# A change to a kernel

A Trainium2 kernel in raw Bass. Each change is traced through the code before it is run; then its result is given, and at the end why.

## The inputs

From the reference program:

~~~python
kernel_name = 'mk_adaln_d1_jaxref_r8_82b8c5'
_drawn_inputs = setup_inputs
def setup_inputs(seed: int=0):
    np.random.seed(seed)
    _w = jnp.asarray
    def _L0_attn_setup():
        import jax, jax.numpy as jnp
        import numpy as np
        NUM_HEADS = 16
        HEAD_DIM = 64
        NEG_INF = -1000000000.0
        def rotary_embedding(x, seq_len, head_dim):
            positions = jnp.arange(seq_len)
            dim_pairs = jnp.arange(0, head_dim, 2)
            freqs = 1.0 / 10000.0 ** (dim_pairs / head_dim)
            angles = positions[:, None] * freqs[None, :]
            cos = jnp.cos(angles)[:, None, :]
            sin = jnp.sin(angles)[:, None, :]
            x1 = x[..., ::2]
            x2 = x[..., 1::2]
            out1 = x1 * cos - x2 * sin
            out2 = x1 * sin + x2 * cos
            return jnp.stack([out1, out2], axis=-1).reshape(x.shape)
        key = jax.random.key(seed)
        k1, k2, k3 = jax.random.split(key, 3)
        batch, seq_len, embed_dim = (2, 256, 128)
        x = jax.random.normal(k1, (batch, seq_len, embed_dim), dtype=jnp.float32)
        W_qkv = jax.random.normal(k2, (embed_dim, 3 * NUM_HEADS * HEAD_DIM), dtype=jnp.float32) * 0.02
        W_out = jax.random.normal(k3, (NUM_HEADS * HEAD_DIM, embed_dim), dtype=jnp.float32) * 0.02
        return {'x': x, 'W_qkv': W_qkv, 'W_out': W_out}
    _L0_attn_in = _L0_attn_setup()
    def _L0_ffn_setup():
        import jax, jax.numpy as jnp
        import numpy as np
        B, S, H, E, K, I = (4, 256, 128, 8, 2, 512)
        GATE_EPS = 1e-06
        LN_EPS = 1e-05
        key = jax.random.key(seed)
        k0, k1, k2, k3 = jax.random.split(key, 4)
        x = jax.random.normal(k0, (B, S, H), jnp.float32)
        gate_w = jax.random.normal(k1, (E, H), jnp.float32) * np.float32(np.sqrt(2.0 / (H + E)))
        expert_bias = jnp.zeros((E,), jnp.float32)
        w_up = jax.random.normal(k2, (E, I, H), jnp.float32) * np.float32(np.sqrt(2.0 / (H + I)))
        w_down = jax.random.normal(k3, (E, H, I), jnp.float32) * np.float32(np.sqrt(2.0 / (H + I)))
        return {'x': x, 'gate_w': gate_w, 'expert_bias': expert_bias, 'w_up': w_up, 'w_down': w_down}
    _L0_ffn_in = _L0_ffn_setup()
    _L0_c = _w((lambda *s: np.random.randn(*s).astype(np.float32) * 0.05)(8, 128))
    _L0_wmod = _w((lambda *s: np.random.randn(*s).astype(np.float32) * 0.05)(128, 6 * 128) * 128 ** (-0.5))
    _d = {'L0_attn_x': _L0_attn_in['x'], 'L0_attn_W_qkv': _L0_attn_in['W_qkv'], 'L0_attn_W_out': _L0_attn_in['W_out'], 'L0_ffn_gate_w': _L0_ffn_in['gate_w'], 'L0_ffn_expert_bias': _L0_ffn_in['expert_bias'], 'L0_ffn_w_up': _L0_ffn_in['w_up'], 'L0_ffn_w_down': _L0_ffn_in['w_down'], 'L0_c': _L0_c, 'L0_wmod': _L0_wmod}
    _x0 = _d['L0_attn_x']
    _d['L0_attn_x'] = jax.random.normal(jax.random.fold_in(jax.random.key(seed), 1), (8, 512, 128), dtype=_x0.dtype)
    del _x0
    return _d
def setup_inputs(seed=0):
    import zlib
    import numpy as np
    out = dict(_drawn_inputs(seed))
    spreads = {'L0_ffn_expert_bias': (0.0, 0.1)}
    factors = {'L0_attn_W_qkv': 5.764, 'L0_attn_W_out': 6.161}
    for name, (base, spread) in spreads.items():
        noise = np.random.default_rng([zlib.crc32(name.encode()), seed]).standard_normal(out[name].shape)
        drawn = base * np.exp(spread * noise) if base else spread * noise
        out[name] = jnp.asarray(drawn.astype(out[name].dtype))
    for name, factor in factors.items():
        out[name] = (out[name] * factor).astype(out[name].dtype)
    return out
~~~

## The kernel

This version passes the check below. Parts that the changes do not touch are left out, as marked.

~~~python
from contextlib import ExitStack
import concourse.bass as bass
from concourse import mybir
F32 = mybir.dt.float32
F32R = mybir.dt.float32r
BF16 = mybir.dt.bfloat16
ACT = mybir.ActivationFunctionType
ALU = mybir.AluOpType
AX = mybir.AxisListType
P = 128
B, S, E = 8, 512, 128
NT = B * S // P
TB = S // P
NH, HD = 16, 64
HP = NH // 2
STEPS = B * HP
NX, I = 8, 512
IC = I // P
GATE_EPS, LN_EPS = 1e-6, 1e-5
MASKED = -1e30
UNITS = [(j, i) for i in (3, 0, 2, 1) for j in (0, 1)]
NU = len(UNITS)
def wait(engine, semaphore, value):
    if not isinstance(value, int) or value > 0:
        engine.wait_ge(semaphore, value)
def in_pairs(engine, count, body):
    body(0, 0)
    body(1, 1)
    with engine.Fori(1, count // 2) as i:
        body(2 * i, 0)
        body(2 * i + 1, 1)
def adaln_kernel(nc, x_in, w_qkv, w_out, gate_w, expert_bias, w_up, w_down, c_t, w_mod,
                 cos_in, sin_in, ident_in, mask_in, rank_in, out):
    ctx = ExitStack()
    with ctx:
        def sem(name):
            return ctx.enter_context(nc.semaphore(name))
        def sb(scope, name, shape, dt=F32):
            return scope.enter_context(nc.sbuf_tensor(name, shape, dt))
        ps = ctx.enter_context(nc.psum_tensor("ps", [P, 8, 512], F32))
        x_all = sb(ctx, "x_all", [P, NT, E])
        acc = sb(ctx, "acc", [P, NT, E])
        h_hi = sb(ctx, "h_hi", [P, NT * P], F32R)
        h_lo = sb(ctx, "h_lo", [P, NT * P], F32R)
        mod = sb(ctx, "mod", [P, B, 4, E])
        ident = sb(ctx, "ident", [P, P])
# ... lines 47 to 54 stand in the diff
        tmp = sb(ctx, "tmp", [P, 4, NT])
        def finish_stats(v, done, st, mean_, rstd_, root, t, n0, s_var, s_root):
            k = [n0]
            def step(ins):
                ins.then_inc(done, 1)
                k[0] = k[0] + 1
                wait(v, done, k[0])
            s0, s1, s2 = t
            step(v.tensor_tensor(s0, st[:, :, 1], st[:, :, 4], op=ALU.add))
            step(v.tensor_tensor(s1, st[:, :, 1], st[:, :, 4], op=ALU.subtract))
            step(v.tensor_scalar(mean_, s0, 0.5, None, ALU.mult))
            step(v.tensor_tensor(s1, s1, s1, op=ALU.mult))
            step(v.tensor_tensor(s2, st[:, :, 2], st[:, :, 5], op=ALU.add))
            step(v.tensor_scalar(s1, s1, 0.25, LN_EPS, ALU.mult, ALU.add))
            v.scalar_tensor_tensor(out=s1, in0=s2, scalar=1.0 / E, in1=s1, op0=ALU.mult,
                                   op1=ALU.add).then_inc(s_var, 1)
            return k, step
        def finish_root(v, step, root, rstd_, t):
            s0, s1, s2 = t
            step(v.reciprocal(rstd_, root))
            step(v.tensor_tensor(s0, rstd_, rstd_, op=ALU.mult))
            step(v.tensor_tensor(s0, s0, s1, op=ALU.mult))
            step(v.tensor_scalar(s0, s0, -0.5, 1.5, ALU.mult, ALU.add))
            step(v.tensor_tensor(rstd_, rstd_, s0, op=ALU.mult))
        att = ctx.enter_context(ExitStack())
        wq_hi = sb(att, "wq_hi", [P, HP * 384], F32R)
        wq_lo = sb(att, "wq_lo", [P, HP * 384], F32R)
        wo = sb(att, "wo", [P, HP * E])
        cos = sb(att, "cos", [P, TB, 256])
        sin = sb(att, "sin", [P, TB, 256])
        ident_b = sb(att, "ident_b", [P, P], BF16)
        mask_b = sb(att, "mask_b", [P, P], BF16)
        with ExitStack() as ph:
            wq_f = sb(ph, "wq_f", [P, HP * 384])
            mask_f = sb(ph, "mask_f", [P, P])
            mod1 = sb(ph, "mod1", [P, B, 2, E])
            ct = sb(ph, "ct", [P, 3, B])
# ... lines 92 to 96 left out
            d_x, d_w, d_c, d_k, s_rep, s_c, s_mm, s_mod, s_mod2, s_st, s_dve, s_var, s_root = (
                sem("a_" + n) for n in ("d_x", "d_w", "d_c", "d_k", "rep", "c", "mm", "mod", "mod2", "st",
                                        "dve", "var", "root"))
            s_xh, s_mul, s_hn, s_tr, s_hi, s_lo, s_whi, s_wlo, s_zero, s_sq, s_mr = (
                sem("a_" + n) for n in ("xh", "mul", "hn", "tr", "hi", "lo", "whi", "wlo", "zero", "sq", "mr"))
            with nc.Block() as block:
                @block.sync
                def _(e):
# ... lines 105 to 111 left out
                def _(e):
                    e.memset(acc[:], 0.0).then_inc(s_zero, 1)
                    wait(e, s_mod, 4)
                    def batch(b, par):
                        wait(e, s_xh, b + 1)
                        e.tensor_tensor(xh[:, par], xh[:, par],
                                        mod1[:, bass.ds(b, 1), 1:2, :].rearrange("p a c f -> p (a c) f")
                                        .to_broadcast([P, TB, E]), op=ALU.mult).then_inc(s_mul, 1)
                        wait(e, s_mul, b + 1)
                        wait(e, s_tr, b - 1)
                        e.tensor_tensor(hn[:, par], xh[:, par],
                                        mod1[:, bass.ds(b, 1), 0:1, :].rearrange("p a c f -> p (a c) f")
                                        .to_broadcast([P, TB, E]), op=ALU.add).then_inc(s_hn, 1)
                    in_pairs(e, B, batch)
                    wait(e, s_whi, 1)
                    e.tensor_tensor(wq_lo[:], wq_f[:], wq_hi[:], op=ALU.subtract).then_inc(s_wlo, 1)
                @block.scalar
                def _(e):
# ... lines 130 to 132 left out
                    e.dma_start(cos[:].rearrange("p t f -> p (t f)"), cos_in).then_inc(d_k, 16)
                    e.dma_start(sin[:].rearrange("p t f -> p (t f)"), sin_in).then_inc(d_k, 16)
                    e.dma_start(wo[:].rearrange("p (h f) -> p h f", h=HP),
# ... lines 136 to 142 left out
                    e.copy(wq_hi[:], wq_f[:]).then_inc(s_whi, 1)
                    wait(e, s_var, 1)
                    e.activation(tmp[:, 3, :], tmp[:, 1, :], ACT.Sqrt).then_inc(s_root, 1)
                    def batch(b, par):
                        wait(e, s_tr, b + 1)
                        e.copy(h_hi[:, bass.ds(b * S, S)], ps[:, par, :]).then_inc(s_hi, 1)
                    in_pairs(e, B, batch)
                @block.tensor
                def _(e):
                    wait(e, s_rep, 1)
                    for b in range(B):
                        mm = e.matmul(ps[:, b, :], crep[:, b, :], wm[:, 0:512], start=True, stop=True)
                        mm.then_inc(s_mm, 1)
                    for b in range(B):
                        wait(e, s_mod2, 1 if b < B // 2 else 2)
                        mm = e.matmul(ps[:, b, 0:256], crep[:, b, :], wm[:, 512:768], start=True, stop=True)
                        mm.then_inc(s_mm, 1)
                    wait(e, d_k, 16 * 8)
                    wait(e, s_mod, 6)
                    def batch(b, par):
                        wait(e, s_hn, b + 1)
                        wait(e, s_lo, b - 1)
                        for t in range(TB):
                            mm = e.transpose(ps[:, par, t * P:(t + 1) * P], hn[:, par, t, :], ident[:])
                        mm.then_inc(s_tr, 1)
                    in_pairs(e, B, batch)
                @block.vector
                def _(e):
                    k = [0]
                    def step(ins):
                        ins.then_inc(s_dve, 1)
                        k[0] += 1
                        wait(e, s_dve, k[0])
                    wait(e, s_c, 1)
                    step(e.tensor_scalar(ct[:, 1, :], ct[:, 1, :], 1.0, None, ALU.add))
                    step(e.reciprocal(ct[:, 2, :], ct[:, 1, :]))
                    step(e.tensor_tensor(ct[:, 1, :], ct[:, 0, :], ct[:, 2, :], op=ALU.mult))
                    e.tensor_copy(crep[:], ct[:, 1, :].unsqueeze(2).to_broadcast([P, B, P])).then_inc(s_rep, 1)
                    wait(e, d_x, 64)
                    for n in range(NT):
                        e.bn_stats(stats[:, n, :], x_all[:, n, :]).then_inc(s_st, 1)
                    wait(e, s_st, NT)
# ... lines 185 to 188 left out
                    for half in range(2):
                        b0 = half * B // 2
                        src = ps[:, b0:b0 + B // 2, :].rearrange("p b (k f) -> p b k f", k=4)
                        e.tensor_copy(mod1[:, b0:b0 + B // 2, 0, :], src[:, :, 0, :]).then_inc(s_mod, 1)
                        e.tensor_scalar(mod1[:, b0:b0 + B // 2, 1, :], src[:, :, 1, :], 1.0, None,
                                        ALU.add).then_inc(s_mod, 1)
                        step(e.tensor_copy(mod[:, b0:b0 + B // 2, 0, :], src[:, :, 2, :]))
                        e.tensor_copy(mod[:, b0:b0 + B // 2, 1, :], src[:, :, 3, :]).then_inc(s_mod2, 1)
                    wait(e, s_mm, 2 * B)
                    src = ps[:, :, :].rearrange("p b (k f) -> p b k f", k=4)
                    e.tensor_scalar(mod[:, :, 2, :], src[:, :, 0, :], 1.0, None, ALU.add).then_inc(s_mod, 1)
                    e.tensor_copy(mod[:, :, 3, :], src[:, :, 1, :]).then_inc(s_mod, 1)
                    wait(e, s_root, 1)
                    finish_root(e, step, tmp[:, 3, :], rstd[:], t3)
                    def batch(b, par):
                        wait(e, s_hn, b - 1)
                        for t in range(TB):
                            ts = e.tensor_scalar(xh[:, par, t, :],
                                                 x_all[:, bass.ds(b * TB + t, 1), :].rearrange("p a f -> p (a f)"),
                                                 mean[:, bass.ds(b * TB + t, 1)], rstd[:, bass.ds(b * TB + t, 1)],
                                                 ALU.subtract, ALU.mult)
                        ts.then_inc(s_xh, 1)
                        wait(e, s_hi, b + 1)
                        e.tensor_tensor(h_lo[:, bass.ds(b * S, S)], ps[:, par, :], h_hi[:, bass.ds(b * S, S)],
                                        op=ALU.subtract).then_inc(s_lo, 1)
                    in_pairs(e, B, batch)
                    wait(e, s_mod, 6)
                    for g, m in enumerate((0, 3)):
                        src = mod[:, :, m, :]
                        step(e.tensor_scalar(gt[:, 0], src, 0.0, 2.0, ALU.is_ge, ALU.mult))
                        step(e.tensor_scalar(gt[:, 0], gt[:, 0], -1.0, None, ALU.add))
                        step(e.scalar_tensor_tensor(out=gt[:, 1], in0=src, scalar=-1.0, in1=src,
                                                    op0=ALU.mult, op1=ALU.max))
                        step(e.scalar_tensor_tensor(out=src, in0=gt[:, 1], scalar=0.25, in1=gt[:, 0],
                                                    op0=ALU.max, op1=ALU.mult))
                    wait(e, d_k, 16 * 8)
                    step(e.tensor_copy(ident_b[:], ident[:]))
# ... lines 226 to 235 stand in the diff
            probt = [sb(ph, f"probt{p}", [P, 2, TB, S]) for p in range(2)]
            nmax = sb(ph, "nmax", [P, 2, NU])
            den = sb(ph, "den", [P, 2, NU])
# ... lines 239 to 256 stand in the diff
                    wait(e, s_hb, 32 * (n + 2))
                if t < 2:
# ... lines 259 to 289 stand in the diff
                g = NU * n + u
                if u == 0:
                    wait(e, v_lo, 2 * n + 2)
                wait(e, a_exp, g - 1)
                j, i = UNITS[u]
                w = width(u)
                o = ps[:, bank_s + u % 2, 0:w]
                rows = slice(j * HD, (j + 1) * HD)
                cols = slice(i * P, (i + 1) * P)
                e.matmul(o, qt[par][0][rows, cols], kt[par][0][rows, 0:w], start=True, stop=False)
                e.matmul(o, qt[par][1][rows, cols], kt[par][0][rows, 0:w], start=False, stop=False)
                e.matmul(o, qt[par][0][rows, cols], kt[par][1][rows, 0:w], start=False, stop=False)
# ... lines 302 to 310 stand in the diff
                mm.then_inc(p_pt, 1)
# ... lines 312 to 324 stand in the diff
                    mm = e.transpose(ps[:, bank_r, i * P:(i + 1) * P],
                                     rrep[:, i, :, :].rearrange("p j f -> p (j f)"), ident[:])
                mm.then_inc(p_r, 1)
            def pe_out(e, n):
                wait(e, v_ot, n + 1)
                for t in range(TB):
# ... lines 331 to 372 stand in the diff
                wait(e, v_max, g + 1)
                wait(e, p_pt, g - 3)
                if u == 0:
                    wait(e, v_rden, n - 1)
# ... lines 377 to 427 stand in the diff
                e.reciprocal(rden[:], den[:, par, :]).then_inc(v_rden, 1)
# ... lines 429 to 490 stand in the diff
                    def load(m, par):
# ... lines 492 to 518 stand in the diff
            WH = NX * I // 2
            wtmp = sb(ph, "wtmp", [P, 2, WH])
            xh = sb(ph, "xh3", [P, 2, TB, E])
            hn = sb(ph, "hn3", [P, 2, TB, E])
            ht = sb(ph, "ht3", [P, 2, S])
            t1 = sb(ph, "t1", [P, 2, TB, E])
            r8 = sb(ph, "r8", [P, 4, NT, NX])
            r1 = sb(ph, "r1", [P, 4, NT])
            (d_w, s_t1, s_x1, s_st, s_dve, s_var, s_root, s_xh, s_mul, s_hn, s_keep, s_tr, s_ht, s_hi, s_lo,
             s_lg, s_lgs, s_whi, s_wlo, s_e) = (
                sem("c_" + n) for n in ("dw", "t1", "x1", "st", "dve", "var", "root", "xh", "mul", "hn", "keep",
                                        "tr", "ht", "hi", "lo", "lg", "lgs", "whi", "wlo", "e"))
            with nc.Block() as block:
                @block.sync
                def _(e):
                    for q in range(4):
                        wait(e, d_w, 16 * q)
                        wait(e, s_wlo, q - 1)
                        e.dma_start(wtmp[:, q % 2, :], (w_up, w_down)[q // 2][:, q % 2 * WH:(q % 2 + 1) * WH])\
                            .then_inc(d_w, 16)
                @block.gpsimd
                def _(e):
                    for q in range(4):
                        wait(e, s_whi, q + 1)
                        cols = slice(q % 2 * WH, (q % 2 + 1) * WH)
                        e.tensor_tensor((wu, wd)[q // 2][1][:, cols], wtmp[:, q % 2, :],
                                        (wu, wd)[q // 2][0][:, cols], op=ALU.subtract).then_inc(s_wlo, 1)
                    def batch(b, par):
                        rows = bass.ds(b * TB, TB)
                        wait(e, s_x1, b - 1)
                        e.tensor_tensor(t1[:, par], acc[:, rows, :],
                                        mod[:, bass.ds(b, 1), 0:1, :].rearrange("p a c f -> p (a c) f")
                                        .to_broadcast([P, TB, E]), op=ALU.mult).then_inc(s_t1, 1)
                    in_pairs(e, B, batch)
                    def batch(b, par):
                        wait(e, s_xh, b + 1)
                        e.tensor_tensor(xh[:, par], xh[:, par],
                                        mod[:, bass.ds(b, 1), 2:3, :].rearrange("p a c f -> p (a c) f")
                                        .to_broadcast([P, TB, E]), op=ALU.mult).then_inc(s_mul, 1)
# ... lines 558 to 560 left out
                        e.tensor_tensor(hn[:, par], xh[:, par],
                                        mod[:, bass.ds(b, 1), 1:2, :].rearrange("p a c f -> p (a c) f")
                                        .to_broadcast([P, TB, E]), op=ALU.add).then_inc(s_hn, 1)
                    in_pairs(e, B, batch)
                @block.scalar
                def _(e):
                    for q in range(4):
                        wait(e, d_w, 16 * (q + 1))
                        e.copy((wu, wd)[q // 2][0][:, q % 2 * WH:(q % 2 + 1) * WH], wtmp[:, q % 2, :]).then_inc(s_whi, 1)
                    wait(e, s_var, 1)
                    e.activation(tmp[:, 3, :], tmp[:, 1, :], ACT.Sqrt).then_inc(s_root, 1)
                    def batch(b, par):
                        wait(e, s_hn, b + 1)
                        e.copy(h2[:, bass.ds(b * TB, TB), :], hn[:, par]).then_inc(s_keep, 1)
# ... lines 575 to 577 left out
                        e.copy(ht[:, par, :], ps[:, par, :]).then_inc(s_ht, 1)
# ... lines 579 to 583 left out
                def _(e):
                    def batch(b, par):
                        wait(e, s_hn, b + 1)
                        wait(e, s_ht, b - 1)
                        for t in range(TB):
                            mm = e.transpose(ps[:, par, t * P:(t + 1) * P], hn[:, par, t, :], ident[:])
                        mm.then_inc(s_tr, 1)
                        wait(e, s_ht, b + 1)
                        wait(e, s_lgs, b - 1)
                        for t in range(TB):
                            mm = e.matmul(ps[:, 2 + par, t * NX:(t + 1) * NX], ht[:, par, t * P:(t + 1) * P],
                                          gate_sb[:], start=True, stop=True)
                        mm.then_inc(s_lg, 1)
                    in_pairs(e, B, batch)
                @block.vector
                def _(e):
                    k = [0]
                    def step(ins):
                        ins.then_inc(s_dve, 1)
                        k[0] += 1
                        wait(e, s_dve, k[0])
                    def batch(b, par):
                        rows = bass.ds(b * TB, TB)
                        wait(e, s_t1, b + 1)
                        e.tensor_tensor(x_all[:, rows, :], x_all[:, rows, :], t1[:, par],
                                        op=ALU.add).then_inc(s_x1, 1)
                    in_pairs(e, B, batch)
                    wait(e, s_x1, B)
                    def batch(b, par):
                        for t in range(TB):
                            e.bn_stats(stats[:, bass.ds(b * TB + t, 1), :].rearrange("p a f -> p (a f)"),
                                       x_all[:, bass.ds(b * TB + t, 1), :].rearrange("p a f -> p (a f)"))\
                                .then_inc(s_st, 1)
                    in_pairs(e, B, batch)
                    wait(e, s_st, NT)
# ... lines 619 to 623 left out
                    def batch(b, par):
                        wait(e, s_hn, b - 1)
                        for t in range(TB):
                            ts = e.tensor_scalar(xh[:, par, t, :],
                                                 x_all[:, bass.ds(b * TB + t, 1), :].rearrange("p a f -> p (a f)"),
# ... lines 629 to 632 left out
                        cols = bass.ds(b * S, S)
                        e.tensor_copy(h_hi[:, cols], ht[:, par, :]).then_inc(s_hi, 1)
                        wait(e, s_hi, b + 1)
                        e.tensor_tensor(h_lo[:, cols], ht[:, par, :], h_hi[:, cols],
                                        op=ALU.subtract).then_inc(s_lo, 1)
                        wait(e, s_lg, b + 1)
                        e.tensor_tensor(logits[:, bass.ds(b * TB, TB), :],
                                        ps[:, 2 + par, 0:TB * NX].rearrange("p (t x) -> p t x", x=NX),
                                        bias_sb[:].unsqueeze(1).to_broadcast([P, TB, NX]),
                                        op=ALU.add).then_inc(s_lgs, 1)
# ... lines 643 to 648 left out
                    e.tensor_reduce(top, logits[:], AX.X, ALU.max).then_inc(s_lgs, 1)
# ... lines 650 to 675 left out
        with ExitStack() as ph:
# ... lines 677 to 686 left out
            (p_up, p_dn, a_ge, v_hi, v_lo, v_acc, v_st, v_var, a_root, v_y, g_y, d_out) = (
                sem("d_" + n) for n in ("up", "dn", "ge", "hi", "lo", "acc", "st", "var", "root", "y", "gy", "out"))
            LAG = 3
            bank_y = 4
            def up(e, n, k):
# ... lines 692 to 695 left out
                cols = bass.ds(n * S, S)
                e.matmul(o, wu[0][:, w], h_hi[:, cols], start=True, stop=False)
                e.matmul(o, wu[0][:, w], h_lo[:, cols], start=False, stop=False)
                e.matmul(o, wu[1][:, w], h_hi[:, cols], start=False, stop=True).then_inc(p_up, 1)
            def down(e, n, k):
                g = NC * n + k
                x, c = divmod(k, IC)
                wait(e, v_lo, g + 1)
                if c == 0:
                    wait(e, v_acc, NX * n + x - 1)
                w = slice(k * E, (k + 1) * E)
                for t in range(TB):
                    o = ps[:, bank_y + x % 2, t * P:(t + 1) * P]
                    cols = slice(t * P, (t + 1) * P)
# ... lines 710 to 712 left out
                    mm = e.matmul(o, hh[:, k % 4, cols], wd[1][:, w], start=False, stop=(c == IC - 1),
                                  skip_group_check=True)
                mm.then_inc(p_dn, 1)
# ... lines 716 to 724 left out
            def act4(e, n, now=True, before=True):
                for k in range(NC):
                    if now:
                        g = NC * n + k
                        wait(e, p_up, g + 1)
                        wait(e, v_lo, g - 3)
                        e.activation(hf[:, k % 4, :], ps[:, k % 4, :], ACT.Gelu).then_inc(a_ge, 1)
# ... lines 732 to 734 left out
            def add_up(e, n, x):
                wait(e, p_dn, NC * n + IC * (x + 1))
                wait(e, v_acc, NX * n + x)
                for t in range(TB):
                    dst = acc[:, bass.ds(n * TB + t, 1), :].rearrange("p a f -> p (a f)")
                    src = ps[:, bank_y + x % 2, t * P:(t + 1) * P]
# ... lines 741 to 747 left out
            def dve4(e, n, now=True, before=True):
                for k in range(NC):
                    if now:
# ... lines 751 to 755 left out
                        e.tensor_tensor(hl[:, k % 4, :], hf[:, k % 4, :], hh[:, k % 4, :],
                                        op=ALU.subtract).then_inc(v_lo, 1)
# ... lines 758 to 763 left out
                    if before and k == 5:
                        m = n - 1
                        wait(e, v_acc, NX * n)
# ... lines 767 to 777 left out
                        def step(ins):
                            ins.then_inc(v_st, 1)
                            at[0] = at[0] + 1
                            wait(e, v_st, at[0])
# ... lines 782 to 788 left out
            def pool4(e, m):
                rows = bass.ds(m * TB, TB)
                wait(e, v_y, m + 1)
                e.tensor_tensor(y4[:], y4[:], h2[:, rows, :], op=ALU.add).then_inc(g_y, 1)
                wait(e, g_y, 3 * m + 1)
                e.tensor_tensor(y4[:], y4[:], mod[:, bass.ds(m, 1), 3:4, :].rearrange("p a c f -> p (a c) f")
                                .to_broadcast([P, TB, E]), op=ALU.mult).then_inc(g_y, 1)
                wait(e, g_y, 3 * m + 2)
                e.tensor_tensor(x_all[:, rows, :], x_all[:, rows, :], y4[:], op=ALU.add).then_inc(g_y, 1)
# ... lines 798 to 802 left out
            with nc.Block() as block:
                @block.tensor
                def _(e):
                    all_batches(e, pe4)
                @block.scalar
                def _(e):
                    all_batches(e, act4)
                @block.vector
                def _(e):
                    all_batches(e, dve4)
                @block.gpsimd
                def _(e):
# ... lines 815 to 817 left out
                def _(e):
                    ov = out.rearrange("(n p) f -> p n f", p=P)
                    with e.Fori(0, B) as m:
                        wait(e, g_y, 3 * m + 3)
                        e.dma_start(ov[:, bass.ds(m * TB, TB), :], x_all[:, bass.ds(m * TB, TB), :]).then_inc(d_out, 16)
# ... lines 823 to 850 left out
        "cos": by_tile(cos4),
        "sin": by_tile(sin4),
# ... lines 853 to 863 left out
~~~

## The check

Each version is built for the chip and then run in the instruction-level simulator with its race detector on. The run must end, and the outputs must be finite and agree with the reference within bounds. A version can fail by a data race, a semaphore race, a deadlock, NaN or inf, wrong values, a read of memory that it has not written, or a refusal by the build. The simulator fills memory that was never written with NaN and refuses most reads of bytes that still belong to an earlier tile. The race detector takes semaphore waits and drains, with what follows from them, as order. Queue order serves between TensorE's matmuls and transposes, except in the row-tile case below; on another engine it does not order a compute instruction's write after an earlier compute instruction's read, whatever the distance. It also counts as data races, when nothing orders them, two engines on one PSUM bank and 32-partition quadrant, reads included; two matmuls from different row tiles of one tiling mode into one bank and quadrant; and two Pool instructions in which different Q7 cores both read or both write the same 16 partitions, the cores being counted from each operand's start partition. A wait on an engine's compute instruction covers its earlier compute instructions. Most reads of SBUF or PSUM bytes last written under another tensor's name are refused, padding included.

## Change 1, to the kernel above

~~~diff
--- before.py
+++ after.py
@@ -47,8 +47,6 @@
         gate_sb = sb(ctx, "gate_sb", [P, NX])
         bias_sb = sb(ctx, "bias_sb", [P, NX])
         rank = sb(ctx, "rank", [P, NX])
-        logits = sb(ctx, "logits", [P, NT, NX])
-        share = sb(ctx, "share", [P, NT, NX])
         stats = sb(ctx, "stats", [P, NT, 6])
         mean = sb(ctx, "mean", [P, NT])
         rstd = sb(ctx, "rstd", [P, NT])
@@ -226,10 +224,9 @@
                     step(e.tensor_copy(mask_b[:], mask_f[:]))
         with ExitStack() as ph:
             hb = [[sb(ph, f"hb{p}{q}", [P, S], F32R) for q in "hl"] for p in range(2)]
-            raw = sb(ph, "raw", [P, TB, 256])
+            raw = [sb(ph, f"raw{p}", [P, TB, 384]) for p in range(2)]
             rot = sb(ph, "rot", [P, TB, 256])
             qk = sb(ph, "qk", [P, TB, 256])
-            v = [sb(ph, f"v{p}", [P, TB, 2 * HD]) for p in range(2)]
             qt = [[sb(ph, f"qt{p}{q}", [P, S], F32R) for q in "hl"] for p in range(2)]
             kt = [[sb(ph, f"kt{p}{q}", [P, S], F32R) for q in "hl"] for p in range(2)]
             prob = sb(ph, "prob", [P, 4, S])
@@ -239,18 +236,21 @@
             rden = sb(ph, "rden", [P, NU])
             rrep = sb(ph, "rrep", [P, TB, 2, HD])
             ones = sb(ph, "ones", [P, NU])
-            rdt = sb(ph, "rdt", [P, S])
             ot = sb(ph, "ot", [P, S])
-            (s_hb, p_prj, p_v, p_tr, p_s, p_pt, p_o, p_r, p_out, a_raw, a_v, a_hi, a_exp, a_pt, a_r,
+            (s_hb, p_prj, p_tr, p_s, p_pt, p_o, p_r, p_out, a_raw, a_hi, a_exp, a_pt, a_r,
              v_max, v_pt, v_cos, v_lo, v_rden, v_ot, v_acc, g_sin, g_rot, g_rep, g_one) = (
                 sem("b_" + n) for n in (
-                    "hb", "prj", "v", "tr", "s", "pt", "o", "r", "out", "araw", "av", "ahi", "aexp", "apt",
+                    "hb", "prj", "tr", "s", "pt", "o", "r", "out", "araw", "ahi", "aexp", "apt",
                     "ar", "vmax", "vpt", "vcos", "vlo", "vrden", "vot", "vacc", "gsin", "grot", "grep", "gone"))
             bank_s, bank_pt, bank_o, bank_r = 2, 4, 6, 7
+            BY_ACT = (0, 3, 4, 7)
             def width(u):
                 return (UNITS[u][1] + 1) * P
-            def work_bank(k, par):
-                return ps[:, (k + par) % 2, :]
+            def stored(n, u):
+                mine = [x for x in range(NU) if (x in BY_ACT) == (u in BY_ACT)]
+                return (a_pt if u in BY_ACT else v_pt), len(mine) * n + mine.index(u) + 1
+            def work_bank(k):
+                return ps[:, k % 2, :]
             def pe_project(e, n, par, t):
                 nxt = 1 - par
                 if t == 0:
@@ -259,31 +259,18 @@
                     wait(e, v_lo, 2 * n + 1 + t)
                 else:
                     wait(e, a_raw, 4 * (n + 1) + t - 1)
-                o = work_bank(t, par)[:, 0:256]
-                wc = ((n + 1) % HP) * 384
+                o = work_bank(t)[:, 0:384]
+                cols = bass.ds(((n + 1) % HP) * 384, 384)
                 hi, lo = (hb[nxt][q][:, t * P:(t + 1) * P] for q in range(2))
-                e.matmul(o, hi, wq_hi[:, bass.ds(wc, 256)], start=True, stop=False)
-                e.matmul(o, lo, wq_hi[:, bass.ds(wc, 256)], start=False, stop=False)
-                e.matmul(o, hi, wq_lo[:, bass.ds(wc, 256)], start=False, stop=True).then_inc(p_prj, 1)
-            def pe_v(e, n, par, last):
-                if not last:
-                    wait(e, a_raw, 4 * (n + 1) + 3)
-                wc = (n % HP) * 384 + 256
+                e.matmul(o, hi, wq_hi[:, cols], start=True, stop=False)
+                e.matmul(o, hi, wq_lo[:, cols], start=False, stop=False)
+                e.matmul(o, lo, wq_hi[:, cols], start=False, stop=True).then_inc(p_prj, 1)
+            def pe_turn(e, n, which):
+                if which == 0:
+                    wait(e, g_rot, 2 * (n + 2))
+                wait(e, a_raw, 4 * (n + 1) + 3 + which)
                 for t in range(TB):
-                    o = work_bank(4, par)[:, t * P:(t + 1) * P]
-                    hi, lo = (hb[par][q][:, t * P:(t + 1) * P] for q in range(2))
-                    e.matmul(o, hi, wq_hi[:, bass.ds(wc, 128)], start=True, stop=False)
-                    e.matmul(o, lo, wq_hi[:, bass.ds(wc, 128)], start=False, stop=False)
-                    mm = e.matmul(o, hi, wq_lo[:, bass.ds(wc, 128)], start=False, stop=True)
-                mm.then_inc(p_v, 1)
-            def pe_turn(e, n, par, which):
-                if which == 0:
-                    wait(e, a_raw, 4 * (n + 1) + 4)
-                    wait(e, g_rot, 2 * (n + 2))
-                else:
-                    wait(e, a_v, n + 1)
-                for t in range(TB):
-                    mm = e.transpose(work_bank(5 + which, par)[:, t * P:(t + 1) * P],
+                    mm = e.transpose(work_bank(which)[:, t * P:(t + 1) * P],
                                      qk[:, t, which * P:(which + 1) * P], ident[:])
                 mm.then_inc(p_tr, 1)
             def pe_scores(e, n, par, u):
@@ -302,9 +289,8 @@
                 e.matmul(ps[:, bank_s + u % 2, w - P:w], ident_b[:], mask_b[:], start=False,
                          stop=True).then_inc(p_s, 1)
             def pe_turn_prob(e, n, u):
-                g = NU * n + u
-                wait(e, a_exp, g + 1)
-                wait(e, a_pt if u % 2 else v_pt, 4 * n + u // 2)
+                wait(e, a_exp, NU * n + u + 1)
+                wait(e, *(stored(n, u - 2) if u >= 2 else stored(n - 1, NU + u - 2)))
                 for kk in range(UNITS[u][1] + 1):
                     mm = e.transpose(ps[:, bank_pt + u % 2, kk * P:(kk + 1) * P],
                                      prob[:, u % 4, kk * P:(kk + 1) * P], ident[:])
@@ -312,13 +298,14 @@
             def pe_values(e, n, par):
                 wait(e, v_pt, 4 * n + 4)
                 wait(e, a_pt, 4 * n + 4)
-                wait(e, a_v, n + 1)
                 wait(e, v_ot, n)
                 for kk in range(TB):
                     for j in range(2):
-                        mm = e.matmul(ps[j * HD:(j + 1) * HD, bank_o, kk * P:S], v[par][:, kk, j * HD:(j + 1) * HD],
+                        mm = e.matmul(ps[j * HD:(j + 1) * HD, bank_o, kk * P:S],
+                                      raw[par][:, kk, 256 + j * HD:256 + (j + 1) * HD],
                                       probt[par][:, j, kk, kk * P:S], start=(kk == 0), stop=(kk == TB - 1))
                 mm.then_inc(p_o, 1)
+            def pe_turn_sum(e, n):
                 wait(e, g_rep, n + 1)
                 wait(e, v_acc, n)
                 for i in range(TB):
@@ -331,42 +318,41 @@
                     mm = e.matmul(ps[:, bank_r, t * P:(t + 1) * P], ot[:, t * P:(t + 1) * P],
                                   wo[:, bass.ds((n % HP) * E, E)], start=True, stop=True)
                 mm.then_inc(p_out, 1)
-            def pe_step(e, n, par, now=True, before=True, after=True):
-                for u in range(NU):
-                    if now:
-                        pe_scores(e, n, par, u)
-                    if u >= 2:
-                        if now:
-                            pe_turn_prob(e, n, u - 2)
-                    elif before:
-                        pe_turn_prob(e, n - 1, NU - 2 + u)
-                    if after and u in (0, 1):
-                        pe_project(e, n, par, 2 * u)
-                        pe_project(e, n, par, 2 * u + 1)
-                    if now and u == 2:
-                        pe_v(e, n, par, not after)
-                    if before and u == 3:
-                        pe_values(e, n - 1, 1 - par)
-                    if after and u == 5:
-                        pe_turn(e, n, par, 0)
-                        pe_turn(e, n, par, 1)
-                    if before and u == 6:
-                        pe_out(e, n - 1)
+            BEFORE, NOW, AFTER = range(3)
+            def run(e, table, parts, n, par, when):
+                for what, arg, of in table:
+                    if when[of]:
+                        parts[what](e, n, par, arg)
+            PE_ORDER = [("turn_prob'", 6, BEFORE), ("turn_prob'", 7, BEFORE), ("values", 0, BEFORE),
+                        ("scores", 0, NOW), ("scores", 1, NOW), ("project", 0, AFTER), ("project", 1, AFTER),
+                        ("turn_sum", 0, BEFORE),
+                        ("turn_prob", 0, NOW), ("scores", 2, NOW), ("turn_prob", 1, NOW), ("scores", 3, NOW),
+                        ("project", 2, AFTER), ("project", 3, AFTER),
+                        ("turn_prob", 2, NOW), ("scores", 4, NOW), ("turn_prob", 3, NOW), ("scores", 5, NOW),
+                        ("out", 0, BEFORE),
+                        ("turn_prob", 4, NOW), ("scores", 6, NOW), ("turn_prob", 5, NOW), ("scores", 7, NOW),
+                        ("turn", 0, AFTER), ("turn", 1, AFTER)]
+            PE_PARTS = {
+                "turn_prob'": lambda e, n, par, u: pe_turn_prob(e, n - 1, u),
+                "turn_prob": lambda e, n, par, u: pe_turn_prob(e, n, u),
+                "values": lambda e, n, par, _: pe_values(e, n - 1, 1 - par),
+                "scores": pe_scores,
+                "project": pe_project,
+                "turn_sum": lambda e, n, par, _: pe_turn_sum(e, n - 1),
+                "out": lambda e, n, par, _: pe_out(e, n - 1),
+                "turn": lambda e, n, par, which: pe_turn(e, n, which)}
             def act_raw(e, n, par, t):
                 m = n + 1
                 wait(e, p_prj, 4 * m + t + 1)
-                wait(e, v_cos, 2 * n + t // 2 + 1)
-                wait(e, g_sin, 4 * n + 2 * (t // 2) + 2)
-                e.copy(raw[:, t, :], work_bank(t, par)[:, 0:256]).then_inc(a_raw, 1)
-            def act_v(e, n, par):
-                wait(e, p_v, n + 1)
-                wait(e, p_o, n - 1)
-                e.copy(v[par][:].rearrange("p t f -> p (t f)"), work_bank(4, par)).then_inc(a_v, 1)
+                if t == 0:
+                    wait(e, p_o, n)
+                e.copy(raw[1 - par][:, t, :], work_bank(t)[:, 0:384]).then_inc(a_raw, 1)
             def act_hi(e, n, par, which):
                 wait(e, p_tr, 2 * (n + 1) + which + 1)
-                wait(e, p_s, NU * n)
+                if which == 0:
+                    wait(e, p_s, NU * n)
                 dst = (qt, kt)[which][1 - par][0]
-                e.copy(dst[:], work_bank(5 + which, par)).then_inc(a_hi, 1)
+                e.copy(dst[:], work_bank(which)).then_inc(a_hi, 1)
             def act_exp(e, n, par, u):
                 g = NU * n + u
                 j, i = UNITS[u]
@@ -377,51 +363,43 @@
                 e.activation(prob[:, u % 4, 0:width(u)], ps[:, bank_s + u % 2, 0:width(u)], ACT.Exp,
                              bias=nmax[:, par, u:u + 1],
                              accum_out=den[:, par, 2 * i + j:2 * i + j + 1]).then_inc(a_exp, 1)
-            def store_prob(e, n, par, u, copy, done):
+            def store_prob(e, n, par, u, copy):
                 j, i = UNITS[u]
                 wait(e, p_pt, NU * n + u + 1)
                 if u < 2:
                     wait(e, p_o, n - 1)
                 copy(probt[par][:, j, 0:i + 1, i * P:(i + 1) * P],
-                     ps[:, bank_pt + u % 2, 0:width(u)].rearrange("p (k q) -> p k q", q=P)).then_inc(done, 1)
+                     ps[:, bank_pt + u % 2, 0:width(u)].rearrange("p (k q) -> p k q", q=P))\
+                    .then_inc(stored(0, u)[0], 1)
             def act_r(e, n):
                 wait(e, p_r, n + 1)
-                wait(e, v_ot, n)
-                e.copy(rdt[:], ps[:, bank_r, :]).then_inc(a_r, 1)
-            def act_step(e, n, par, now=True, before=True, after=True):
-                for u in range(NU):
-                    if now:
-                        act_exp(e, n, par, u)
-                    if u >= 2:
-                        if now and u % 2:
-                            store_prob(e, n, par, u - 2, e.copy, a_pt)
-                    elif before and u % 2:
-                        store_prob(e, n - 1, 1 - par, NU - 2 + u, e.copy, a_pt)
-                    if after and u in (0, 1):
-                        act_raw(e, n, par, 2 * u)
-                        act_raw(e, n, par, 2 * u + 1)
-                    if now and u == 2:
-                        act_v(e, n, par)
-                    if before and u == 4:
-                        act_r(e, n - 1)
-                    if after and u == 5:
-                        act_hi(e, n, par, 0)
-                        act_hi(e, n, par, 1)
+                wait(e, p_out, n)
+                e.copy(ot[:], ps[:, bank_r, :]).then_inc(a_r, 1)
+            ACT_ORDER = [("store'", 7, BEFORE), ("exp", 0, NOW), ("exp", 1, NOW), ("raw", 0, AFTER),
+                         ("raw", 1, AFTER), ("sum", 0, BEFORE), ("store", 0, NOW), ("exp", 2, NOW), ("exp", 3, NOW),
+                         ("raw", 2, AFTER), ("raw", 3, AFTER), ("exp", 4, NOW), ("store", 3, NOW), ("exp", 5, NOW),
+                         ("store", 4, NOW), ("exp", 6, NOW), ("exp", 7, NOW), ("hi", 0, AFTER), ("hi", 1, AFTER)]
+            ACT_PARTS = {
+                "store'": lambda e, n, par, u: store_prob(e, n - 1, 1 - par, u, e.copy),
+                "store": lambda e, n, par, u: store_prob(e, n, par, u, e.copy),
+                "exp": act_exp,
+                "raw": act_raw,
+                "sum": lambda e, n, par, _: act_r(e, n - 1),
+                "hi": act_hi}
             def dve_max(e, n, par, u):
-                g = NU * n + u
-                wait(e, p_s, g + 1)
+                wait(e, p_s, NU * n + u + 1)
                 e.tensor_reduce(nmax[:, par, u:u + 1], ps[:, bank_s + u % 2, 0:width(u)], AX.X, ALU.max,
                                 negate=True).then_inc(v_max, 1)
-            def dve_cos(e, n, half):
+            def dve_cos(e, n, par, half):
                 m = n + 1
                 wait(e, a_raw, 4 * m + 2 * half + 2)
                 wait(e, p_tr, 2 * m)
                 t = slice(2 * half, 2 * half + 2)
-                e.tensor_tensor(qk[:, t, :], raw[:, t, :], cos[:, t, :], op=ALU.mult).then_inc(v_cos, 1)
+                e.tensor_tensor(qk[:, t, :], raw[1 - par][:, t, 0:256], cos[:, t, :], op=ALU.mult).then_inc(v_cos, 1)
             def dve_lo(e, n, par, which):
                 wait(e, a_hi, 2 * (n + 1) + which + 1)
                 hi, lo = (qt, kt)[which][1 - par]
-                e.tensor_tensor(lo[:], work_bank(5 + which, par), hi[:], op=ALU.subtract).then_inc(v_lo, 1)
+                e.tensor_tensor(lo[:], work_bank(which), hi[:], op=ALU.subtract).then_inc(v_lo, 1)
             def dve_rden(e, n, par):
                 wait(e, a_exp, NU * (n + 1))
                 wait(e, g_rep, n)
@@ -429,62 +407,55 @@
             def dve_ot(e, n):
                 wait(e, a_r, n + 1)
                 wait(e, p_o, n + 1)
-                wait(e, p_out, n)
-                e.tensor_tensor(ot[:], ps[:, bank_o, :], rdt[:], op=ALU.mult).then_inc(v_ot, 1)
+                e.tensor_tensor(ot[:], ps[:, bank_o, :], ot[:], op=ALU.mult).then_inc(v_ot, 1)
             def dve_acc(e, n):
                 wait(e, p_out, n + 1)
                 wait(e, v_acc, n)
                 dst = acc[:, bass.ds((n // HP) * TB, TB), :]
                 e.tensor_tensor(dst, ps[:, bank_r, :].rearrange("p (t f) -> p t f", t=TB), dst,
                                 op=ALU.add).then_inc(v_acc, 1)
-            def dve_step(e, n, par, now=True, before=True, after=True):
-                for u in range(NU):
-                    if now:
-                        dve_max(e, n, par, u)
-                    if before and u == 0:
-                        dve_rden(e, n - 1, 1 - par)
-                    if u >= 2:
-                        if now and u % 2 == 0:
-                            store_prob(e, n, par, u - 2, e.tensor_copy, v_pt)
-                    elif before and u % 2 == 0:
-                        store_prob(e, n - 1, 1 - par, NU - 2 + u, e.tensor_copy, v_pt)
-                    if after and u in (1, 2):
-                        dve_cos(e, n, u - 1)
-                    if before and u == 5:
-                        dve_ot(e, n - 1)
-                    if after and u in (6, 7):
-                        dve_lo(e, n, par, u - 6)
-                    if before and u == 7:
-                        dve_acc(e, n - 1)
-            def pool_step(e, n, par, now=True, before=True, after=True):
-                if before:
-                    wait(e, v_rden, n)
-                    wait(e, p_r, n - 1)
-                    wide = rden[:].unsqueeze(2).to_broadcast([P, NU, HD])
-                    e.tensor_tensor(rrep[:].rearrange("p t j f -> p (t j) f"), wide,
-                                    ones[:].unsqueeze(2).to_broadcast([P, NU, HD]), op=ALU.mult).then_inc(g_rep, 1)
-                if not after:
-                    return
+            DVE_ORDER = [("rden", 0, BEFORE), ("store'", 6, BEFORE), ("max", 0, NOW), ("max", 1, NOW),
+                         ("cos", 0, AFTER), ("ot", 0, BEFORE), ("max", 2, NOW), ("store", 1, NOW), ("max", 3, NOW),
+                         ("store", 2, NOW), ("max", 4, NOW), ("cos", 1, AFTER), ("max", 5, NOW), ("max", 6, NOW),
+                         ("acc", 0, BEFORE), ("store", 5, NOW), ("max", 7, NOW), ("lo", 0, AFTER), ("lo", 1, AFTER)]
+            DVE_PARTS = {
+                "rden": lambda e, n, par, _: dve_rden(e, n - 1, 1 - par),
+                "store'": lambda e, n, par, u: store_prob(e, n - 1, 1 - par, u, e.tensor_copy),
+                "store": lambda e, n, par, u: store_prob(e, n, par, u, e.tensor_copy),
+                "max": dve_max,
+                "cos": dve_cos,
+                "ot": lambda e, n, par, _: dve_ot(e, n - 1),
+                "acc": lambda e, n, par, _: dve_acc(e, n - 1),
+                "lo": dve_lo}
+            def pool_rep(e, n):
+                wait(e, v_rden, n + 1)
+                wait(e, p_r, n)
+                e.tensor_tensor(rrep[:].rearrange("p t j f -> p (t j) f"),
+                                rden[:].unsqueeze(2).to_broadcast([P, NU, HD]),
+                                ones[:].unsqueeze(2).to_broadcast([P, NU, HD]), op=ALU.mult).then_inc(g_rep, 1)
+            def pool_rotate(e, n, par, half):
                 m = n + 1
-                for half in range(2):
-                    t = slice(2 * half, 2 * half + 2)
-                    def part(x, k):
-                        return x[:, t, :].rearrange("p t (h k f) -> p (t h) k f", k=2, f=HD // 2)[:, :, k, :]
-                    wait(e, a_raw, 4 * m + 2 * half + 2)
-                    wait(e, g_rot, 2 * n + half + 1)
-                    for k in range(2):
-                        e.tensor_tensor(part(rot, k), part(raw, 1 - k), part(sin, k), op=ALU.mult).then_inc(g_sin, 1)
-                    wait(e, v_cos, 2 * m + half + 1)
-                    wait(e, g_sin, 4 * m + 2 * half + 2)
-                    e.tensor_tensor(qk[:, t, :], qk[:, t, :], rot[:, t, :], op=ALU.add).then_inc(g_rot, 1)
-            def all_steps(e, step):
-                step(e, -1, 1, now=False, before=False)
-                step(e, 0, 0, before=False)
+                t = slice(2 * half, 2 * half + 2)
+                def part(x, k, width=256):
+                    return x[:, t, 0:256].rearrange("p t (h k f) -> p t h k f", k=2, f=HD // 2)[:, :, :, k, :]
+                wait(e, a_raw, 4 * m + 2 * half + 2)
+                wait(e, g_rot, 2 * m - 1 + half)
+                for k in range(2):
+                    e.tensor_tensor(part(rot, k), part(raw[1 - par], 1 - k), part(sin, k), op=ALU.mult)\
+                        .then_inc(g_sin, 1)
+                wait(e, v_cos, 2 * m + half + 1)
+                wait(e, g_sin, 4 * m + 2 * half + 2)
+                e.tensor_tensor(qk[:, t, :], qk[:, t, :], rot[:, t, :], op=ALU.add).then_inc(g_rot, 1)
+            POOL_ORDER = [("rep", 0, BEFORE), ("rotate", 0, AFTER), ("rotate", 1, AFTER)]
+            POOL_PARTS = {"rep": lambda e, n, par, _: pool_rep(e, n - 1), "rotate": pool_rotate}
+            def all_steps(e, table, parts):
+                run(e, table, parts, -1, 1, (False, False, True))
+                run(e, table, parts, 0, 0, (False, True, True))
                 with e.Fori(0, (STEPS - 2) // 2) as i:
-                    step(e, 2 * i + 1, 1)
-                    step(e, 2 * i + 2, 0)
-                step(e, STEPS - 1, 1, after=False)
-                step(e, STEPS, 0, now=False, after=False)
+                    run(e, table, parts, 2 * i + 1, 1, (True, True, True))
+                    run(e, table, parts, 2 * i + 2, 0, (True, True, True))
+                run(e, table, parts, STEPS - 1, 1, (True, True, False))
+                run(e, table, parts, STEPS, 0, (True, False, False))
             with nc.Block() as block:
                 @block.sync
                 def _(e):
@@ -492,27 +463,29 @@
                         cols = bass.ds(e.snap((m // HP) * S) if not isinstance(m, int) else (m // HP) * S, S)
                         if isinstance(m, int):
                             wait(e, s_hb, 32 * m)
-                        wait(e, p_v, m - 1)
+                        wait(e, p_prj, 4 * (m - 1))
                         for q, src in enumerate((h_hi, h_lo)):
                             e.dma_start(hb[par][q][:].bitcast(F32), src[:, cols].bitcast(F32)).then_inc(s_hb, 16)
                     in_pairs(e, STEPS, load)
                 @block.tensor
                 def _(e):
-                    all_steps(e, pe_step)
+                    all_steps(e, PE_ORDER, PE_PARTS)
                 @block.scalar
                 def _(e):
-                    all_steps(e, act_step)
+                    all_steps(e, ACT_ORDER, ACT_PARTS)
                 @block.vector
                 def _(e):
-                    all_steps(e, dve_step)
+                    all_steps(e, DVE_ORDER, DVE_PARTS)
                 @block.gpsimd
                 def _(e):
                     e.memset(ones[:], 1.0).then_inc(g_one, 1)
                     wait(e, g_one, 1)
-                    all_steps(e, pool_step)
+                    all_steps(e, POOL_ORDER, POOL_PARTS)
         att.close()
         ffn = ctx.enter_context(ExitStack())
         h2 = sb(ffn, "h2", [P, NT, E])
+        logits = sb(ffn, "logits", [P, NT, NX])
+        share = sb(ffn, "share", [P, NT, NX])
         wu = [sb(ffn, f"wu{q}", [P, NX * I], F32R) for q in "hl"]
         wd = [sb(ffn, f"wd{q}", [P, NX * IC * E], F32R) for q in "hl"]
         with ExitStack() as ph:
~~~

### Trace

1. Diff, hunk by hunk.
 - `logits`, `share` leave `ctx` and reappear in `ffn`.
 - `raw` becomes two `[P, TB, 384]` tensors; `v` and `rdt` go, as do `p_v`, `a_v`.
 - `BY_ACT` and `stored` are new; `work_bank(k)` loses its parity (banks 0, 1).
 - `pe_project` writes 384 columns; `pe_v` goes; `pe_turn` and `pe_turn_prob` waits change.
 - `pe_values` reads V from `raw`; `pe_turn_sum` is split off; order tables replace the step functions.
 - `act_raw`, `act_hi`, `store_prob`, `act_r` (now writes `ot`), `dve_cos`, `dve_lo`, `dve_ot` (in place) and Pool's `part` change.
 - `load` waits on `p_prj` instead of `p_v`.

2. Space and names. Per partition, `raw` takes 2*6144 = 12288 bytes where `raw` plus `v` took 4096 + 2*2048 = 8192; `rdt` frees 2048 and the two moved tensors free 2048 during attention. The net growth is zero. `logits` is first written by the `tensor_tensor(logits[...])` of the c phase, before `tensor_reduce(top, logits[:]...)`. The first write of `share` is in left-out lines.

3. Banks 0 and 1. Project t=0 waits `v_lo >= 2n+1` and t=1 `2n+2`: these are `dve_lo` 0 and 1 of step n-1, the last readers of banks 0 and 1. t=2 waits `a_raw >= 4(n+1)+1`, which is raw 0. Turn 0 waits `4(n+1)+3` (raw 2, bank 0), turn 1 `4(n+1)+4` (raw 3, bank 1). `dve_lo` follows `a_hi`, so ACT and DVE never read one bank together. Each reuse has its own count.

4. `stored`. ACT stores in the order 0, 3, 4, then 7 at the head of the next step; DVE 1, 2, 5, then 6. For u=0 the wait is unit 6 of n-1: `v_pt >= 4(n-1)+4 = 4n`. For u=1, unit 7: `a_pt >= 4n`. u=2: `a_pt >= 4n+1`; u=5: unit 3, `a_pt >= 4n+2`; u=7: unit 5, `v_pt >= 4n+3`. The counts match the table orders.

5. Does removing `a_v` leave V unordered? `pe_values` for m reads `raw[m%2]`. PE's `pe_turn` for m already waited `a_raw >= 4m+4`, so V is there. On rewriting, `act_raw` at step n fills the buffer of n+1, last read by values of n-1; `if t == 0: wait(e, p_o, n)` covers exactly that. The older cos and rotate reads are behind `g_rot`, which PE waited for at the turn. The missing `v_cos` and `g_sin` waits cost nothing.

6. `ot` in place. `act_r` waits `p_out >= n`, so the previous out matmuls have finished with `ot`, and those followed `v_ot`. `dve_ot` waits `a_r >= n+1` and `p_o >= n+1`; `pe_out` waits `v_ot`. Bank 7 passes PE, ACT, PE, DVE through `p_r`, `a_r`/`v_ot`, `p_out`, `v_acc`. That chain holds.

7. `probt`: the first store of each engine is u=0 (ACT) and u=1 (DVE), both under `if u < 2: wait(e, p_o, n - 1)`. Pool's `part` now yields partition plus three free dimensions on `raw`, since rows of 384 do not merge with 64-wide heads; that fits the three 3-D patterns that the Trainium skill gives for the tensor-tensor form.

8. Is there a wait cycle? Middle step n: DVE rden feeds Pool rep; ACT `store'` 7 and DVE `store'` 6 feed values, which feed raw 0. Scores 0 and 1 feed the first maxima and exps; project 0/1 feed raw 0/1, then cos 0. `turn_sum` follows rep; ACT `sum` follows it; DVE `ot` follows `sum`. Turn_prob 0, scores 2, max 2, exp 2 go on; DVE store 1 needs turn_prob 1, ahead of scores 3. Project 2/3 need raw 0/1, already queued earlier on ACT. `out` needs `ot`; scores 6 needs exp 4; exp 7 needs turn_prob 3. Turn needs Pool's rotate, which needs cos 1, placed before max 5. No cycle appears. The prologue n=-1 runs only project, raw, cos, rotate, turn, hi, lo, each with waits of non-positive value skipped.

9. `load`. The old wait was `p_v >= m-1`, the new one `wait(e, p_prj, 4 * (m - 1))`. For overwriting `hb[par]` the new count is right: load m reuses the buffer of m-2, whose four projects bring `p_prj` to 4(m-1), and V is now in those projects. What else did the old wait carry?

10. In the old code `pe_v` of step m-2 raised `p_v` to m-1, and in that step it stood after the projects for m-1, whose first waits `s_hb >= 32(n+2) = 32m`. So load m was issued only after loads 0..m-1 had fully landed. The explicit `wait(e, s_hb, 32 * m)` sits under `if isinstance(m, int)`, so inside the `Fori` nothing else supplies that order.

11. New code by numbers. m=0: no wait. m=1: `s_hb >= 32`, two DMAs issued. m=2 (loop): only `p_prj >= 4`, i.e. the projects of step -1, which needed `s_hb >= 32`. PE's wait for 64 comes in step 0, after those. Load 1 may still be in flight when load 2 is issued.

12. Both loads increment `s_hb`. PE's wait `s_hb >= 64`, meant for load 1, can be met by 32 from load 0 plus a mix of load 1 and load 2. The Trainium skill states that two DMAs in flight sharing one semaphore can satisfy such a wait before the earlier one has landed, and that one issuing queue does not give completion order. A middle trip, m=10: the wait is `p_prj >= 36`, the projects for 8, which needed `s_hb >= 288`; load 9 brings 320 and is unconfirmed, load 10 starts. The same holds to m=63.

13. Could another edge order load 1 before load 2 on the sync queue? The body of `load` has only these waits, and `p_prj >= 4(m-1)` carries PE's knowledge up to the projects for m-2. Nothing else closes it.

14. Weighing. Space, bank reuse, store counts, `raw`, `ot` and engine order hold. The lost order in `load` is present on every schedule as a missing edge, whether or not timing exposes it in values: PE's `s_hb` wait can be met by increments of the next load. A read of stale `hb` would be its consequence, and the semaphore check should meet it first. The forecast is a semaphore race on `s_hb`.

Verdict before the run: it fails with a semaphore race (chance of passing: 8 in 100).

### Result

The version failed with a semaphore race.

~~~text
SemaphoreRace: PE (I-619) waits for semaphore $124 b_hb >= 64, which can be met by SP (I-536) (incremented it to 48), SP (I-537) (incremented it to 64) and also by SP (I-558) (incremented it to 80), SP (I-561) (incremented it to 96): on hardware the wait may pass after either.
~~~

## Trying a fix

Step 11 found this fault: PE's I-619, `b_hb >= 64`, counts load 1 (SP I-536, I-537), while load 2 (I-558, I-561) can raise it first. Looped loads lack their wait for `32 * m`; restoring that order on SP keeps the new `p_prj` count for buffer reuse.

~~~diff
--- before.py
+++ after.py
@@ -462,6 +462,5 @@
                     def load(m, par):
                         cols = bass.ds(e.snap((m // HP) * S) if not isinstance(m, int) else (m // HP) * S, S)
-                        if isinstance(m, int):
-                            wait(e, s_hb, 32 * m)
+                        wait(e, s_hb, 32 * m)
                         wait(e, p_prj, 4 * (m - 1))
                         for q, src in enumerate((h_hi, h_lo)):
~~~

Every load now starts after all increments of the earlier loads, so load 2's come after the 64 that PE counts, and likewise on each trip. Inside the `Fori` the value is an expression, as in the `p_prj` wait beside it. The wait needs only earlier DMAs, so it closes no cycle. Buffer reuse stays under `p_prj`. The remaining risk is a second fault in the reordered engines that this message hid; the printed counts show none. Chance of passing: 87 in 100.

The patched version passed the check.

The pass confirms that the missing order in `load` was the fault, and that no second one showed in this check; the patched version was not run on a chip. The patch cures it and keeps the rest of the change. It allows one load in flight at a time, as the kernel before the change did (step 10). By the code, `wait(e, p_prj, 4 * (m - 1) + 1)` could supply the order instead: it follows PE's own wait for load m-1. No run tried that.

## Why change 1 failed

The deciding rule is that an increment which a wait did not count must be ordered after that wait, or after the increments it did count. The Trainium skill (DMA page) gives the chip side: two DMAs in flight on one semaphore can fill a wait before the earlier has landed, seen on trn2 as stale reads. So a chip could read stale `hb`. Before the change, `p_v` protected these lines.

The trace in hindsight. Steps 10 to 12 decided it, and they hold: the trace saw that `p_v` had also carried the order of the earlier loads. Step 8 found no wait cycle, and step 7 found Pool's new operand shape legal; the patched version keeps those tables and that shape, so its build and run settle both for the check. Step 2 left the first write of `share` to left-out lines.

To carry over. When a wait that frees a DMA buffer is swapped for an earlier one, check whether the old wait also ensured that the previous load on the same semaphore had landed before the next was issued. If it did, keep that order by another wait, or give each buffer its own semaphore.
